# A change to a kernel

A Trainium2 kernel in raw Bass. Each change is traced through the code before it is run; then its result is given, and at the end why.

## The inputs

From the reference program:

~~~python
kernel_name = 'mk_seq_postln_d1_jaxref_r2_72dee5'
_drawn_inputs = setup_inputs
def setup_inputs(seed: int=0):
    np.random.seed(seed)
    _w = jnp.asarray
    def _L0_attn_setup():
        import jax, jax.numpy as jnp
        import numpy as np
        D_MODEL = 512
        NUM_HEADS = 16
        B, S = (1, 2048)
        key = jax.random.key(seed)
        kx, kq, kk, kv, ko = jax.random.split(key, 5)
        std = (1.0 / D_MODEL) ** 0.5
        def trunc(k):
            return std * jax.random.truncated_normal(k, -3.0, 3.0, (D_MODEL, D_MODEL), dtype=jnp.float32)
        return {'x': jax.random.normal(kx, (B, S, D_MODEL), dtype=jnp.float32), 'W_Q': trunc(kq), 'W_K': trunc(kk), 'W_V': trunc(kv), 'W_O': trunc(ko)}
    _L0_attn_in = _L0_attn_setup()
    def _L0_ffn_setup():
        import jax, jax.numpy as jnp
        import numpy as np
        B, S, D, E = (2, 1024, 512, 8)
        key = jax.random.key(seed)
        ks = jax.random.split(key, 5)
        x = jax.random.normal(ks[0], (B, S, D), dtype=jnp.float32)
        router_w = jax.random.normal(ks[1], (E, D), dtype=jnp.float32) * 0.02
        router_b = jnp.zeros((E,), dtype=jnp.float32)
        expert_w = jax.random.normal(ks[2], (E, D, D), dtype=jnp.float32) * 0.02
        expert_b = jnp.zeros((E, D), dtype=jnp.float32)
        return {'x': x, 'router_w': router_w, 'router_b': router_b, 'expert_w': expert_w, 'expert_b': expert_b}
    _L0_ffn_in = _L0_ffn_setup()
    _d = {'L0_attn_x': _L0_attn_in['x'], 'L0_attn_W_Q': _L0_attn_in['W_Q'], 'L0_attn_W_K': _L0_attn_in['W_K'], 'L0_attn_W_V': _L0_attn_in['W_V'], 'L0_attn_W_O': _L0_attn_in['W_O'], 'L0_ffn_router_w': _L0_ffn_in['router_w'], 'L0_ffn_router_b': _L0_ffn_in['router_b'], 'L0_ffn_expert_w': _L0_ffn_in['expert_w'], 'L0_ffn_expert_b': _L0_ffn_in['expert_b']}
    _x0 = _d['L0_attn_x']
    _d['L0_attn_x'] = jax.random.normal(jax.random.fold_in(jax.random.key(seed), 1), (8, 1024, 512), dtype=_x0.dtype)
    del _x0
    return _d
def setup_inputs(seed=0):
    import zlib
    import numpy as np
    out = dict(_drawn_inputs(seed))
    spreads = {'L0_ffn_router_b': (0.0, 0.1), 'L0_ffn_expert_b': (0.0, 0.347)}
    factors = {}
    for name, (base, spread) in spreads.items():
        noise = np.random.default_rng([zlib.crc32(name.encode()), seed]).standard_normal(out[name].shape)
        drawn = base * np.exp(spread * noise) if base else spread * noise
        out[name] = jnp.asarray(drawn.astype(out[name].dtype))
    for name, factor in factors.items():
        out[name] = (out[name] * factor).astype(out[name].dtype)
    return out
~~~

## The kernel

This version passes the check below. Parts that the changes do not touch are left out, as marked.

~~~python
from contextlib import ExitStack
import concourse.bass as bass
from concourse import mybir
F32 = mybir.dt.float32
F32R = mybir.dt.float32r
BF16 = mybir.dt.bfloat16
I32 = mybir.dt.int32
U32 = mybir.dt.uint32
ALU = mybir.AluOpType
ACT = mybir.ActivationFunctionType
AX = mybir.AxisListType
P = 128
BATCHES, SEQ, D = 8, 1024, 512
HEADS, DH = 16, 32
EXPERTS = 8
KT = D // P
UNITS = HEADS // 4
BANK = 512
HALVES = SEQ // BANK
ROWT = SEQ // P
# ... lines 21 to 25 left out
SETS = 3
# ... lines 27 to 36 left out
    def __init__(self, ctx, nc, name, per, first, before=0):
        self.sem, self.per = ctx.enter_context(nc.semaphore(name)), per
        self.first, self.before = first, before
    def at(self, loop, count):
        assert count + self.before + self.first > 0
        return loop * self.per + (count + self.before + self.first)
# ... lines 43 to 45 left out
def hold(eng, passed):
    eng.sem_inc(passed, 1)
def split_weights(nc, xt, xt_raw, x_t, w_qk_parts, w_vo_parts, wq_t, wk_t, wv_t, wo_t):
    with ExitStack() as ctx:
# ... lines 50 to 60 left out
        def _(sp):
            def load_x(k):
                sp.dma_start(xt_raw[:, k % 2, :], x_t[k * P:(k + 1) * P, 0:SEQ]).then_inc(x_in[k % 2], 16)
            for i, w in enumerate((wq_t, wk_t, wv_t, wo_t)):
                sp.dma_start(raw[i][:, :].rearrange("p (k n) -> p k n", k=KT),
# ... lines 66 to 75 left out
            for k in range(2, KT):
# ... lines 77 to 86 left out
        def _(act):
# ... lines 88 to 90 left out
            for k in range(KT):
# ... lines 92 to 94 left out
        def _(dve):
# ... lines 96 to 99 left out
            for k in range(KT):
# ... lines 101 to 103 left out
def attend(nc, region_end, xt, xt_raw, x_t, x_rows, router_w_t, router_b, w_qk_parts, w_vo, dispatched):
    with ExitStack() as ctx:
        def sb(name, shape, dt=F32):
            return ctx.enter_context(nc.sbuf_tensor(name, shape, dt))
        def sem(name):
            return ctx.enter_context(nc.semaphore(name))
        starting = []
        def signal(name, per, before=0, dma=False):
            starting.append(Signal(ctx, nc, name, per, 16 if dma else 1, before))
            return starting[-1]
        w_qk = sb("w_qk", [P, 2, 2, KT, P], F32R)
        q_st = [sb(f"q_stack{s}", [P, 4, SEQ], F32R) for s in range(SETS)]
        k_st = [sb(f"k_stack{s}", [P, 4, SEQ], F32R) for s in range(SETS)]
        v = sb("v", [P, ROWT, D])
        parts = sb("parts", [P, 2, 2, BANK], F32R)
# ... lines 119 to 124 stand in the diff
        neg_max = sb("neg_max", [4 * ROWT, P], F32R)
        ident = sb("ident", [P, P])
# ... lines 127 to 131 left out
        ones_f = sb("ones_f", [P, DH])
        rw = sb("rw", [P, KT, EXPERTS])
# ... lines 134 to 148 left out
        proj = [ctx.enter_context(nc.psum_tensor(f"proj{i}", [P, BANK], F32)) for i in range(2)]
        maxp = [ctx.enter_context(nc.psum_tensor(f"maxp{i}", [P, BANK], F32)) for i in range(2)]
        score = [ctx.enter_context(nc.psum_tensor(f"score{i}", [P, BANK], F32)) for i in range(2)]
        y_ps = ctx.enter_context(nc.psum_tensor("y_ps", [P, BANK], F32))
        den_ps = ctx.enter_context(nc.psum_tensor("den_ps", [P, BANK], F32))
        logit_ps = y_ps[:, 0:ROWT * EXPERTS].rearrange("p (t e) -> p t e", e=EXPERTS)
        rank_ps = den_ps[:, 0:ROWT * EXPERTS].rearrange("p (t e) -> p t e", e=EXPERTS)
        total_ps = den_ps[:, 64:64 + ROWT * EXPERTS].rearrange("p (t e) -> p t e", e=EXPERTS)
        NPROJ = UNITS * 2 * HALVES
        V_AHEAD = 6
        QUARTER = ROWT // HALVES
        JOBS = NPROJ + ROWT + UNITS + ROWT + ROWT
        AHEAD = 4 + V_AHEAD
        STILES = 4 * sum(1 + (t * P >= BANK) for t in range(ROWT))
        GROUPS = STILES // 4
        MAX_TILES = []
        for qb in range(ROWT):
            for j in range(1 + (qb * P >= BANK)):
                cols = min((qb + 1) * P - j * BANK, BANK)
                diag = cols - P if (qb + 1) * P <= (j + 1) * BANK else None
                for h in range(0, 4, min(BANK // cols, 4)):
                    MAX_TILES.append((qb, range(h, h + min(BANK // cols, 4)), j, cols, diag))
        MTILES = len(MAX_TILES)
        HALF0 = BANK // P
# ... lines 173 to 176 left out
        held_sp, held_pool, held_dve = sem("held_sp"), sem("held_pool"), sem("held_dve")
        xt_in = [signal(f"xt_in{i}", 2 * 16, dma=True) for i in range(2)]
        xt_high = signal("xt_high", KT)
        xt_low = signal("xt_low", KT)
# ... lines 181 to 189 left out
        max_ready = signal("max_ready", UNITS)
        neg_in = signal("neg_in", UNITS * 16, dma=True)
# ... lines 192 to 197 stand in the diff
        y_ready = signal("y_ready", UNITS * HALVES * QUARTER)
        wo_in = signal("wo_in", 16, dma=True)
# ... lines 200 to 204 left out
        var_ready = signal("var_ready", HALVES)
        rstd_ready = signal("rstd_ready", HALVES)
# ... lines 207 to 212 left out
        onehot_ready = signal("onehot_ready", 1)
        ranks_done = signal("ranks_done", 1)
# ... lines 215 to 222 stand in the diff
        AHEAD_JOBS = [("p", 0, 0), ("p", 0, 1), ("v", 0), ("v", 1), ("p", 0, 2), ("v", 2), ("p", 0, 3), ("v", 3),
                      ("v", 4), ("v", 5)]
# ... lines 225 to 227 left out
        job_names += [("o", i) for i in O_GROUP.values()] + CLOSING
# ... lines 229 to 231 left out
        def place_of(b, name):
            names = AHEAD_JOBS if b is None else last_names if isinstance(b, int) else job_names
            n = names.index(name)
            return n % 2, n // 2
        def wait_job(eng, b, sems, name):
            bank, n = place_of(b, name)
            s = sems[bank]
            eng.wait_ge(s.sem, s.early(n + 1) if b is None else s.at(b, n + 1))
            return proj[bank]
        def wait_last_batch(eng, b, sems):
            for s in sems:
                eng.wait_ge(s.sem, s.at(b, 0))
        def weighed(eng, b, n):
            eng.wait_ge(probs_used.sem, probs_used.at(b, n))
        def tile_turn(b, u):
            return 0 if b is None else (u - 1) % UNITS
        def stacked(eng, b, slot, tiles):
            s, count = stack_in[slot], tiles * STACK_GAIN
            eng.wait_ge(s.sem, s.early(count) if b is None else s.at(b, count))
        def max_bank(u, i):
            return (maxp + score)[i % 4] if u == 0 else maxp[i % 2]
        def column(kb, t):
            return max(kb * P - t * BANK, 0)
# ... lines 255 to 266 left out
        SCORE_GROUPS = [(t, kb) for t in range(HALVES) for kb in range((t + 1) * BANK // P)]
        assert len(SCORE_GROUPS) == GROUPS
        block = ctx.enter_context(nc.Block())
        def send_tile(sp, b, u, o, t):
            wait_job(sp, b, proj_free, ("p", u, 2 * o + t))
            if b is not None:
                hold(sp, held_sp)
            dst = (q_st, k_st)[o][u % SETS]
# ... lines 275 to 280 stand in the diff
                sp.sem_inc(s.sem, s.first)
            def load_w(u, o):
# ... lines 283 to 287 left out
            def load_wv(done):
                sp.dma_start(q_st[WV_SET][:, :, :].rearrange("p h n -> p (h n)").bitcast(F32), w_vo[0]).then_inc(done, 16)
            def send(b, u):
                for o in (Q, K):
                    for t in range(HALVES):
# ... lines 293 to 301 left out
            def one_pass(b, last):
                def load_x(tb):
                    hold(sp, held_sp)
# ... lines 305 to 307 left out
                hold(sp, held_sp)
                send(b, 1)
                hold(sp, held_sp)
                wait_last_batch(sp, b, proj_free)
                hold(sp, held_sp)
                for k in range(0 if last else 2):
                    load_xt(b + 1, k)
                wait_job(sp, b, proj_full, ("v", 6))
                hold(sp, held_sp)
                wait_job(sp, b, proj_full, ("v", 7))
                hold(sp, held_sp)
                send(b, 2)
                hold(sp, held_sp)
                weighed(sp, b, GROUPS)
                hold(sp, held_sp)
                send(b, 3)
                hold(sp, held_sp)
                weighed(sp, b, GROUPS * 2)
                sp.dma_start(q_st[WO_SET][:, :, :].rearrange("p h n -> p (h n)").bitcast(F32), w_vo[1]).then_inc(wo_in.sem, 16)
                if not last:
                    for k in range(2, KT):
                        hold(sp, held_sp)
                        sp.wait_ge(xt_high.sem, xt_high.at(b, k - 1))
                        hold(sp, held_sp)
                        sp.wait_ge(xt_low.sem, xt_low.at(b, k - 1))
                        hold(sp, held_sp)
                        load_xt(b + 1, k)
                    weighed(sp, b, GROUPS * 3)
                    load_wv(wv_in.sem)
                    hold(sp, held_sp)
                    sp.wait_ge(xt_high.sem, xt_high.at(b, KT))
                    hold(sp, held_sp)
                    sp.wait_ge(xt_low.sem, xt_low.at(b, KT))
# ... lines 341 to 345 left out
                if not last:
# ... lines 347 to 351 left out
        def _(pool):
# ... lines 353 to 358 left out
            def split_low(k, count):
                pool.wait_ge(xt_high.sem, count)
                nc.gpsimd.tensor_tensor(xt[:, LO, k, :], xt_raw[:, k % 2, :], xt[:, HI, k, :].bitcast(F32),
                                        ALU.subtract).then_inc(xt_low.sem, 1)
            link(nc.gpsimd.memset(ident[:, :], 0.0))
            link(nc.gpsimd.memset(ones_b[:, :], 1.0))
            link(nc.gpsimd.memset(ones_f[:, :], 1.0))
# ... lines 366 to 381 left out
            for s in range(SETS):
                link(nc.gpsimd.memset(k_st[s][3 * DH:3 * DH + 1, :, :].bitcast(F32), 1.0))
            link(nc.gpsimd.memset(rows[:, 0, 0:ID_COL], 0.0))
            link(nc.gpsimd.memset(rows[:, 0, ID_COL:ROW], float(NO_TOKEN)))
# ... lines 386 to 398 stand in the diff
                        pool.wait_ge(var_ready.sem, var_ready.at(b, half + 1))
                        nc.gpsimd.tensor_tensor(rstd[:, of], var_eps[:, of], half_neg[:, of], ALU.pow)\
                            .then_inc(rstd_ready.sem, 1)
                pool.wait_ge(dest_ready.sem, dest_ready.at(b, 1))
                hold(pool, held_pool)
# ... lines 404 to 412 left out
        def _(act):
            def split_high(k, count):
                act.wait_ge(xt_in[k % 2].sem, count)
                nc.scalar.activation(xt[:, HI, k, :], xt_raw[:, k % 2, :], ACT.Copy).then_inc(xt_high.sem, 1)
            def free_of(b, name):
                return proj_free[place_of(b, name)[0]].sem
            def high(b, u, i):
                o, t = divmod(i, HALVES)
                bank = wait_job(act, b, proj_full, ("p", u, i))
                if b is not None or o == K:
# ... lines 423 to 432 left out
            def one_pass(b, last):
                def negate(u):
# ... lines 435 to 437 left out
                        .then_inc(free_of(b, ("m", u)), 1)
                    wait_job(act, b, proj_free, ("m", u))
# ... lines 440 to 446 stand in the diff
                    if tb == 0:
                        act.wait_ge(y_ready.sem, y_ready.at(b, QUARTER * (UNITS * HALVES - 1)))
                    if tb >= QUARTER:
                        act.wait_ge(y_ready.sem, y_ready.at(b, QUARTER * (UNITS * HALVES - 1) + tb - QUARTER + 1))
# ... lines 451 to 461 left out
                negate(0)
                take_v(b, ROWT - 1)
# ... lines 464 to 470 stand in the diff
                                wait_job(act, b, proj_full, ("p", 3, 2))
                                wait_job(act, b, proj_full, ("p", 3, 3))
                            k = j // 2
                            split_high(k, xt_in[k % 2].at(b, 16 * (k // 2 + 1)))
# ... lines 475 to 480 stand in the diff
                            nc.scalar.activation(probs[:, 4 * (n % 2) + h, c:BANK], score[h % 2][:, c:BANK],
                                                 ACT.Exp, scale=SCALE).then_inc(exp_done.sem, 1)
# ... lines 483 to 489 stand in the diff
                        if u == UNITS - 1:
                            for tb in HIGH_GROUP.get(j, ()):
                                high_y(tb)
                copy_sums(2 * UNITS - 1)
                for name in CLOSING:
                    if name[0] == "v":
                        if name[1] < 2:
                            high_y(QUARTER + name[1])
                        if not last:
                            take_v(b, name[1])
                    if name[0] == "x":
                        tb = name[1]
                        bank = wait_job(act, b, proj_full, name)
                        nc.scalar.activation(probs[:, tb, :], bank[:, :], ACT.Copy).then_inc(free_of(b, name), 1)
                        if tb < 2:
                            high_y(QUARTER + 2 + tb)
                    if name[0] == "p" and not last:
# ... lines 507 to 516 left out
        def _(dve):
            def low(b, u, i):
                bank, _ = place_of(b, ("p", u, i))
                n = 4 * tile_turn(b, u) + i
                dve.wait_ge(part_high.sem, part_high.early(n + 1) if b is None else part_high.at(b, n + 1))
# ... lines 522 to 527 left out
            def one_pass(b, last):
                def reduce_tile(u, i):
                    qb, heads, j, cols, _ = MAX_TILES[i]
                    tiles = max_bank(u, i)[:, 0:len(heads) * cols].rearrange("p (h c) -> p h c", c=cols)
                    n = MTILES * u + i
                    dve.wait_ge(max_full.sem, max_full.at(b, n + 1))
                    nc.vector.tensor_reduce(tile_max[:, j, heads[0]:heads[-1] + 1, qb], tiles, AX.X, ALU.max)\
                        .then_inc(max_free[n % 2].sem, 1)
                def unit_max(u):
                    half = BANK // P
# ... lines 538 to 542 left out
                    nc.vector.tensor_copy(rm[:, :, 0:half], tile_max[:, 0, :, 0:half]).then_inc(max_step.sem, 1)
                    nc.vector.tensor_tensor(rm[:, :, half:ROWT], tile_max[:, 0, :, half:ROWT],
                                            tile_max[:, 1, :, half:ROWT], ALU.max).then_inc(max_ready.sem, 1)
                def y_of(n):
                    u, t = divmod(n, HALVES)
                    return rows[:, 4 * t:4 * t + 4, u * P:(u + 1) * P]
                def copy_y(n):
                    weighed(dve, b, GROUPS * (n // HALVES) + (HALF0 if n % HALVES == 0 else GROUPS))
                    if n == 0:
                        dve.wait_ge(scattered.sem, scattered.at(b, 0))
                    nc.vector.tensor_copy(y_of(n), y_ps[:, :].rearrange("p (t q) -> p t q", q=P))\
                        .then_inc(y_copied.sem, 1)
                def divide(n, tiles=range(QUARTER)):
                    for t in tiles:
                        cols, count = slice(t * P, (t + 1) * P), QUARTER * n + t + 1
                        if t == 0:
                            dve.wait_ge(sums_copied.sem, sums_copied.at(b, n + 1))
                            dve.wait_ge(y_copied.sem, y_copied.at(b, n + 1))
                        nc.vector.reciprocal(sums[:, cols], sums[:, cols]).then_inc(recip_done.sem, 1)
                        dve.wait_ge(recip_done.sem, recip_done.at(b, count))
                        nc.vector.tensor_tensor(y_of(n)[:, t, :], y_of(n)[:, t, :], sums[:, cols], ALU.mult)\
                            .then_inc(y_ready.sem, 1)
                def residual(tb):
                    bank = wait_job(dve, b, proj_full, ("o", tb))
                    dve.wait_ge(x_in_dma[tb % 2].sem, x_in_dma[tb % 2].at(b, 16 * (tb // 2 + 1)))
                    nc.vector.tensor_tensor(rows[:, tb, 0:D], bank[:, :], x_in[:, tb % 2, :], ALU.add)\
# ... lines 569 to 572 left out
                    hold(dve, held_dve)
                    nc.vector.bn_aggr(mv[:, tb, :], stats[:, tb, :]).then_inc(norm_step.sem, 1)
                def variance(half):
                    of = slice(QUARTER * half, QUARTER * (half + 1))
                    dve.wait_ge(norm_step.sem, norm_step.at(b, 2 * QUARTER * (half + 1)))
                    nc.vector.tensor_scalar(var_eps[:, of], mv[:, of, 1], EPS, None, ALU.add).then_inc(var_ready.sem, 1)
                def normalize(half):
                    dve.wait_ge(rstd_ready.sem, rstd_ready.at(b, half + 1))
                    for tb in range(QUARTER * half, QUARTER * (half + 1)):
# ... lines 582 to 587 left out
                        low(b, 1, name[2])
                unit_max(0)
                for u in range(UNITS):
                    for j in range(GROUPS):
                        if u and j == 0:
# ... lines 593 to 606 stand in the diff
                                low(b, u + 2, i)
                        for i in due[3:]:
                            reduce_tile(u + 1, i)
# ... lines 610 to 612 left out
                        if u < UNITS - 1 and j == 10:
                            divide(2 * u)
                        if u == UNITS - 1 and j in O_GROUP:
                            residual(O_GROUP[j])
                copy_y(2 * UNITS - 1)
                divide(2 * UNITS - 1)
                residual(QUARTER - 1)
                variance(0)
                normalize(0)
                for tb in range(QUARTER, ROWT):
# ... lines 623 to 626 left out
                for i in range(0 if last else 2):
# ... lines 628 to 638 left out
                link(nc.vector.tensor_scalar(token[:, :], token[:, :], float(SEQ), None, ALU.add))
                dve.wait_ge(logits_done.sem, logits_done.at(b, ROWT))
                link(nc.vector.tensor_tensor(pick[:, :, :], logit_ps, per_expert(rb[:, :]), ALU.add))
# ... lines 642 to 650 left out
                for i in range(2, 2 if last else 4):
                    low(b, 0, i)
                dve.wait_ge(exp_route.sem, exp_route.at(b, 1))
                link(nc.vector.tensor_reduce(small[:, 2, :], expo[:, :, :], AX.X, ALU.add))
# ... lines 655 to 658 left out
                for tb in range(ROWT):
                    dve.wait_ge(route_step.sem, route_step.at(b, step))
                    after = base[:, tb + 1, :] if tb + 1 < ROWT else region_end[:, :]
                    nc.vector.tensor_tensor(after, total_ps[:, tb, :], base[:, tb, :], ALU.add)\
# ... lines 663 to 665 left out
                link(nc.vector.tensor_tensor(base[:, :, :], rank_ps, base[:, :, :], ALU.add))
# ... lines 667 to 674 left out
        def _(pe):
# ... lines 676 to 684 left out
            def project(b, u, i, cs):
                o, t = divmod(i, HALVES)
                bank, _ = place_of(b, ("p", u, i))
                if 0 in cs:
                    begin(b, ("p", u, i))
                    if t == 0:
                        turn = tile_turn(b, u)
                        pe.wait_ge(w_in[o].sem, w_in[o].early(16) if b is None else w_in[o].at(b, 16 * turn))
                for c in cs:
                    k, (ws, xs) = c // 3, MM3[c % 3]
                    mm = nc.tensor.matmul(proj[bank][:, :], w_qk[:, o, ws, k, :], xt[:, xs, k, t * BANK:(t + 1) * BANK],
                                          start=c == 0, stop=c == 3 * KT - 1)
                if ALL[-1] in cs:
                    mm.then_inc(proj_full[bank].sem, 1)
            def values(b, tb, cs=ALL):
# ... lines 700 to 703 left out
                for c in cs:
                    k, (xs, ws) = c // 3, MM3[c % 3]
                    mm = nc.tensor.matmul(proj[bank][:, :], xt[:, xs, k, tb * P:(tb + 1) * P], wv[:, ws, k, :],
                                          start=c == 0, stop=c == 3 * KT - 1)
                if ALL[-1] in cs:
                    mm.then_inc(proj_full[bank].sem, 1)
# ... lines 710 to 717 left out
            def one_pass(b, last):
# ... lines 719 to 721 left out
                def max_tile(u, i):
                    qb, heads, j, cols, diag = MAX_TILES[i]
                    n = MTILES * u + i
                    bank = max_bank(u, i)
                    free = max_free[n % 2]
                    pe.wait_ge(free.sem, free.at(b, n // 2 if u else max(n // 2 - 1, 0)))
                    if n == 2:
                        pe.wait_ge(exp_done.sem, exp_done.at(b, 0))
                    for place, h in enumerate(heads):
                        to = min(place * cols + max(cols, 256), BANK)
                        mm = nc.tensor.matmul(bank[:, place * cols:to], q_st[u % SETS][0:3 * DH, h, qb * P:(qb + 1) * P],
                                              k_st[u % SETS][0:3 * DH, h, j * BANK:j * BANK + to - place * cols],
                                              start=True, stop=True, skip_group_check=True)
                    if diag is not None:
                        for place in range(len(heads)):
                            mm = nc.tensor.matmul(bank[:, place * cols + diag:place * cols + diag + P], ident_b[:, :], mask_qk[:, :],
                                                  start=False, stop=True, skip_group_check=True)
                    mm.then_inc(max_full.sem, 1)
                def score_tile(u, j, h):
                    t, kb = SCORE_GROUPS[j]
                    i = STILES * u + 4 * j + h
                    c = column(kb, t)
                    c0 = min(c, BANK - 256)
                    pe.wait_ge(exp_done.sem, exp_done.at(b, max(i - 1, 0)))
                    mm = nc.tensor.matmul(score[h % 2][:, c0:BANK], k_st[u % SETS][0:3 * DH + 1, h, kb * P:(kb + 1) * P],
                                          q_st[u % SETS][0:3 * DH + 1, h, t * BANK + c0:(t + 1) * BANK],
                                          start=True, stop=True)
                    if kb * P >= t * BANK:
# ... lines 750 to 774 stand in the diff
                    bank, full = begin(b, ("m", u))
                    nc.tensor.transpose(bank[0:4 * ROWT, 0:P], row_max[:, :], ident[:, :]).then_inc(full, 1)
                wo = q_st[WO_SET][:, :, :].rearrange("p (c k) (l n) -> p c (k l) n", c=2, n=D)
                def output(tb):
                    bank, full = begin(b, ("o", tb))
                    pe.wait_ge(y_low.sem, y_low.at(b, tb + 1))
                    for c in range(3 * UNITS):
                        g, (ys, ws) = c // 3, MM3[c % 3]
                        mm = nc.tensor.matmul(bank[:, :], parts[:, tb % 2, ys, g * P:(g + 1) * P], wo[:, ws, g, :],
                                              start=c == 0, stop=c == 3 * UNITS - 1)
                    mm.then_inc(full, 1)
                def turn(tb):
                    pe.wait_ge(normed.sem, normed.at(b, tb + 1))
                    bank, full = begin(b, ("x", tb))
                    for k in range(KT):
                        mm = nc.tensor.transpose(bank[:, k * P:(k + 1) * P], rows[:, tb, k * P:(k + 1) * P], ident[:, :])
                    mm.then_inc(full, 1)
                def logits(tb):
                    wait_job(pe, b, proj_free, ("x", tb))
                    if tb == 0:
                        pe.wait_ge(y_copied.sem, y_copied.at(b, UNITS * HALVES))
                        pe.wait_ge(sums_copied.sem, sums_copied.at(b, UNITS * HALVES))
                    for k in range(KT):
                        mm = nc.tensor.matmul(logit_ps[:, tb, :], probs[:, tb, k * P:(k + 1) * P], rw[:, k, :],
                                              start=k == 0, stop=k == KT - 1, skip_group_check=True)
                    mm.then_inc(logits_done.sem, 1)
# ... lines 801 to 813 left out
                for u in range(UNITS):
                    for j in range(GROUPS):
# ... lines 816 to 818 left out
                            stacks_ready(u + 1)
                        if j == 0:
# ... lines 821 to 831 stand in the diff
                            passed += share
                            upto = len(maxed) * passed // total
                            for i in maxed[laid:upto]:
                                max_tile(u + 1, i)
                            laid = upto
                        if u == 0 and j == 0:
# ... lines 838 to 851 stand in the diff
                closing = LAST_CLOSING if last else CLOSING
# ... lines 853 to 858 stand in the diff
                        project(b, 0, name[2], ALL)
                    else:
# ... lines 861 to 863 left out
                if last:
# ... lines 865 to 874 left out
def run_experts(nc, region_end, expert_w_t, expert_b, dispatched, unread, out):
    RING = 4
# ... lines 877 to 879 left out
    TABLE = STEPS + AHEAD
    with ExitStack() as ctx:
        def sb(name, shape, dt=F32):
            return ctx.enter_context(nc.sbuf_tensor(name, shape, dt))
        def sem(name):
            return ctx.enter_context(nc.semaphore(name))
        starting = []
        def signal(name, per=RING, before=0, first=RING, dma=False):
            starting.append(Signal(ctx, nc, name, per, 16 if dma else first, before))
            return starting[-1]
        weight = sb("weight", [P, 2, EXPERTS * KT * D], F32R)
        w_raw = sb("w_raw", [P, RAWS, KT * D])
# ... lines 892 to 919 left out
        work = sb("work", [P, 2, TABLE])
# ... lines 921 to 924 left out
        xt_ps = [ctx.enter_context(nc.psum_tensor(f"xt_ps{i}", [P, BANK], F32)) for i in range(2)]
        y_ps = [ctx.enter_context(nc.psum_tensor(f"ye_ps{i}", [P, BANK], F32)) for i in range(RING)]
# ... lines 927 to 939 left out
        held_sp, held_pool, held_dve = sem("held_sp2"), sem("held_pool2"), sem("held_dve2")
        got_in = [signal(f"got_in{i}", 16, 16 * (i < AHEAD), dma=True) for i in range(RING)]
        turned = signal("turned", before=1)
        xt_high = signal("xe_high", before=1)
# ... lines 944 to 953 left out
        def _(sp):
            for s in starting:
                sp.sem_inc(s.sem, s.first)
            def load(at, slot):
                hold(sp, held_sp)
                row = sp.value_load(start[0:1, at], min_val=0, max_val=SPARE)
                sp.dma_start(got[:, slot, :], dispatched[bass.ds(row, P), :]).then_inc(got_in[slot].sem, 16)
            for e in range(EXPERTS):
# ... lines 962 to 971 left out
                if e in (1, 2):
                    if e == 2:
                        sp.wait_ge(bias_low, 1)
                    half = slice((e - 1) * RING * D, e * RING * D)
# ... lines 976 to 1038 left out
        def _(act):
            def high(slot):
                nc.scalar.activation(xt[:, slot, HI, :], xt_ps[slot][:, :], ACT.Copy).then_inc(xt_high.sem, 1)
# ... lines 1042 to 1066 left out
        def _(dve):
# ... lines 1068 to 1102 left out
            for e in range(EXPERTS):
                if e == EXPERTS - 2:
                    dve.wait_ge(xt_high.sem, xt_high.early(1))
# ... lines 1106 to 1110 left out
                if e in (1, 2):
                    half = bias[0:2, (e - 1) * RING * D:e * RING * D]
                    dve.wait_ge(bias_high, e)
                    nc.vector.scalar_tensor_tensor(out=half, in0=half.bitcast(F32), scalar=minus_row[:, :],
                                                   in1=bias_raw, op0=ALU.mult, op1=ALU.add).then_inc(bias_low, 1)
            with dve.Fori(0, STEPS // RING) as i:
                for s in range(RING):
                    dve.wait_ge(xt_high.sem, xt_high.at(i, s + 1))
# ... lines 1119 to 1123 left out
                    nc.vector.scalar_tensor_tensor(out=y[:, s, :], in0=y_ps[s][:, :], scalar=got[:, s, W_COL:W_COL + 1],
                                                   in1=got[:, s, 0:D], op0=ALU.mult, op1=ALU.add).then_inc(summed.sem, 1)
# ... lines 1126 to 1131 left out
        def _(pe):
            def turn(slot, bank):
                for k in range(KT):
                    mm = nc.tensor.transpose(xt_ps[bank][:, k * P:(k + 1) * P], got[:, slot, k * P:(k + 1) * P],
                                             ident[:, :])
                mm.then_inc(turned.sem, 1)
# ... lines 1138 to 1142 left out
            with pe.Fori(0, STEPS // RING) as i:
                for s in range(RING):
# ... lines 1145 to 1152 left out
                    nc.tensor.matmul(y_ps[s][:, :], pick_bias[:, :], bias[:, bass.ds(e * D, D)], start=True, stop=False)
                    for c in range(3 * KT):
                        k, (xs, ws) = c // 3, MM3[c % 3]
                        mm = nc.tensor.matmul(y_ps[s][:, :], xt[:, s % 2, xs, k * P:(k + 1) * P],
                                              weight[:, ws, bass.ds(e * (KT * D) + k * D, D)],
                                              start=False, stop=c == 3 * KT - 1)
                    mm.then_inc(y_full.sem, 1)
# ... lines 1160 to 1162 left out
def run(nc, x_t, x_rows, wq_t, wk_t, wv_t, wo_t, router_w_t, router_b, expert_w_t, expert_b, out=None):
    w_qk_parts = nc.dram_tensor("w_qk_parts", [UNITS, 2, P, 2 * KT * P], F32).ap()
    w_vo_parts = nc.dram_tensor("w_vo_parts", [2, P, 2 * KT * D], F32).ap()
    dispatched = nc.dram_tensor("dispatched", [SPARE + P, ROW], F32).ap()
    unread = nc.dram_tensor("unread", [4 * P, ROW], F32).ap()
    with ExitStack() as ctx:
        region_end = ctx.enter_context(nc.sbuf_tensor("region_end", [P, EXPERTS], F32))
        with ExitStack() as attention:
            xt = attention.enter_context(nc.sbuf_tensor("xt", [P, 2, KT, SEQ], F32R))
# ... lines 1172 to 1174 left out
        if out is not None:
            run_experts(nc, region_end, expert_w_t, expert_b, dispatched, unread, out)
def kernel(**inputs):
    import numpy as np
    import concourse.bacc as bacc
# ... lines 1180 to 1182 left out
    def heads_innermost(w):
        return np.asarray(w).T.reshape(D, UNITS, 4, DH).transpose(0, 1, 3, 2).reshape(D, D)
    laid_out = {
# ... lines 1186 to 1192 left out
        "router_b": np.asarray(inputs["L0_ffn_router_b"]),
        "expert_w_t": np.asarray(inputs["L0_ffn_expert_w"]).transpose(0, 2, 1),
# ... lines 1195 to 1201 stand in the diff
    run(nc, out=out, **aps)
    result = run_bass_kernel_spmd(nc, [laid_out], core_ids=[0])
    return result.results[0]["out"].reshape(BATCHES, SEQ, D)
~~~

## The check

Each version is built for the chip and then run in the instruction-level simulator with its race detector on. The run must end, and the outputs must be finite and agree with the reference within bounds. A version can fail by a data race, a semaphore race, a deadlock, NaN or inf, wrong values, a read of memory that it has not written, or a refusal by the build. The simulator fills memory that was never written with NaN and refuses most reads of bytes that still belong to an earlier tile.

## Change 1, to the kernel above

~~~diff
--- before.py
+++ after.py
@@ -119,6 +119,7 @@
         probs = sb("probs", [P, 8, BANK])
         rows = sb("rows", [P, ROWT, ROW])
         x_in = xt_raw[:, :, 0:D]
+        key_sum = sb("key_sum", [P, 4, BANK])
         sums = sb("sums", [P, BANK])
         tile_max = sb("tile_max", [P, 2, 4, ROWT])
         row_max = sb("row_max", [P, 4 * ROWT])
@@ -192,6 +193,9 @@
         score_full = signal("score_full", UNITS * STILES)
         exp_done = signal("exp_done", UNITS * STILES)
         probs_used = signal("probs_used", UNITS * GROUPS)
+        added = signal("added", UNITS * GROUPS)
+        added_too = signal("added_too", GROUPS)
+        den_done = signal("den_done", UNITS * HALVES)
         y_copied = signal("y_copied", UNITS * HALVES)
         sums_copied = signal("sums_copied", UNITS * HALVES)
         recip_done = signal("recip_done", UNITS * HALVES * QUARTER)
@@ -215,8 +219,9 @@
         dest_ready = signal("dest_ready", 1)
         scattered = Signal(ctx, nc, "scattered", ROWT * 16, 16)
         OPENING = [("p", 1, 0), ("p", 1, 1), ("v", 6), ("p", 1, 2), ("p", 1, 3)]
-        O_GROUP = {8: 0, 9: 1, 10: 2}
-        HIGH_GROUP = {7: (0, 1), 8: (2,), 9: (3,)}
+        DEN_GROUP = 4, 0
+        O_GROUP = {9: 0, 10: 1, 11: 2}
+        HIGH_GROUP = {7: (0, 1), 9: (2,), 10: (3,)}
         CLOSING = [("o", 3), ("v", 0), ("v", 1), ("o", 4), ("x", 0), ("o", 5), ("x", 1), ("o", 6), ("x", 2), ("o", 7),
                    ("x", 3), ("p", 0, 0), ("p", 0, 1), ("v", 2), ("x", 4), ("x", 5), ("x", 6), ("x", 7),
                    ("p", 0, 2), ("p", 0, 3), ("v", 3), ("v", 4), ("v", 5)]
@@ -275,6 +280,23 @@
             for block_row, part in enumerate(((HI, HI, LO), (HI, LO, HI))[o]):
                 sp.dma_start(dst[DH * block_row:DH * (block_row + 1), :, t * BANK:(t + 1) * BANK].bitcast(F32),
                              parts[:, t, part, :].bitcast(F32)).then_inc(stack_in[t].sem, 16)
+        def add_up(eng, ops, b, u, j, heads, done, held):
+            t, kb = SCORE_GROUPS[j]
+            n = GROUPS * u + j
+            c, slot = column(kb, t), 4 * (n % 2)
+            new = probs[:, slot + heads.start:slot + heads.stop, c:BANK]
+            old = key_sum[:, heads, c:BANK]
+            if kb == 0:
+                eng.wait_ge(den_done.sem, den_done.at(b, HALVES * u + t))
+                hold(eng, held)
+                eng.wait_ge(exp_done.sem, exp_done.at(b, 4 * (n + 1)))
+                hold(eng, held)
+                ops.tensor_copy(old, new).then_inc(done.sem, 1)
+            else:
+                eng.wait_ge(done.sem, done.at(b, n if done is added else j))
+                hold(eng, held)
+                eng.wait_ge(exp_done.sem, exp_done.at(b, 4 * (n + 1)))
+                ops.tensor_tensor(old, old, new, ALU.add).then_inc(done.sem, 1)
         @block.sync
         def _(sp):
             for s in starting:
@@ -386,13 +408,22 @@
             nc.gpsimd.dma_start(dispatched[SPARE:SPARE + P, :], rows[:, 0, :]).then_inc(scattered.sem, 16)
             nc.gpsimd.memset(small[:, :, :], 0.0).then_inc(setup_done, 1)
             def one_pass(b, last):
-                for k in range(0 if last else KT):
-                    split_low(k, xt_high.at(b, k + 1))
-                for tb in range(ROWT):
+                def low_y(tb):
                     pool.wait_ge(y_high.sem, y_high.at(b, tb + 1))
                     nc.gpsimd.tensor_tensor(parts[:, tb % 2, LO, :], rows[:, tb, 0:D],
                                             parts[:, tb % 2, HI, :].bitcast(F32), ALU.subtract)\
                         .then_inc(y_low.sem, 1)
+                for u in range(UNITS):
+                    heads = slice(0, 4 if u < UNITS - 1 else 2)
+                    for j in range(GROUPS):
+                        add_up(pool, nc.gpsimd, b, u, j, heads, added, held_pool)
+                        if u == 2 and j in (2, 4, 6, 8) and not last:
+                            split_low(j // 2 - 1, xt_high.at(b, j // 2))
+                        if u == UNITS - 1:
+                            for tb in HIGH_GROUP.get(j, ()):
+                                low_y(tb)
+                for tb in range(QUARTER, ROWT):
+                    low_y(tb)
                     if tb in (QUARTER + 1, ROWT - 1):
                         half = 0 if tb < ROWT - 1 else 1
                         of = slice(QUARTER * half, QUARTER * (half + 1))
@@ -440,7 +471,7 @@
                     act.dma_start(q_st[u % SETS][3 * DH:3 * DH + 1, :, :].rearrange("p h (t c) -> p (h t) c", c=P).bitcast(F32),
                                   neg_max[:, :].bitcast(F32)).then_inc(neg_in.sem, 16)
                 def copy_sums(n):
-                    weighed(act, b, GROUPS * (n // HALVES) + (HALF0 if n % HALVES == 0 else GROUPS))
+                    act.wait_ge(den_done.sem, den_done.at(b, n + 1))
                     act.wait_ge(y_ready.sem, y_ready.at(b, QUARTER * n))
                     nc.scalar.activation(sums[:, :], den_ps[:, :], ACT.Copy).then_inc(sums_copied.sem, 1)
                 def high_y(tb):
@@ -464,7 +495,7 @@
                 act.wait_ge(logits_done.sem, logits_done.at(b, 0))
                 for u in range(UNITS):
                     for j, (t, kb) in enumerate(SCORE_GROUPS):
-                        if u and j == 0:
+                        if u and j == DEN_GROUP[1] + 1:
                             copy_sums(2 * u - 1)
                         if u == 2 and j in (1, 3, 5, 7) and not last:
                             if j == 1:
@@ -475,6 +506,9 @@
                         n = GROUPS * u + j
                         if n >= 2:
                             weighed(act, b, n - 1)
+                            act.wait_ge(added.sem, added.at(b, n - 1))
+                            if u == UNITS - 1 and j >= 2:
+                                act.wait_ge(added_too.sem, added_too.at(b, j - 1))
                         for h in range(4):
                             c = column(kb, t)
                             act.wait_ge(score_full.sem, score_full.at(b, 4 * n + h + 1))
@@ -483,7 +517,7 @@
                         if u + 2 < UNITS:
                             for i in tiles_made(j):
                                 high(b, u + 2, i)
-                        if j == HALF0:
+                        if j == DEN_GROUP[0] + 1:
                             copy_sums(2 * u)
                         if u + 1 < UNITS and j == MAX_GROUPS[u > 0][1]:
                             negate(u + 1)
@@ -593,14 +627,16 @@
                             copy_y(2 * u - 1)
                         if j == HALF0 + 1:
                             copy_y(2 * u)
-                            if u == UNITS - 1:
-                                divide(2 * u)
+                        if u == UNITS - 1:
+                            add_up(dve, nc.vector, b, u, j, slice(2, 4), added_too, held_dve)
+                        if u == UNITS - 1 and j == DEN_GROUP[0] + 2:
+                            divide(2 * u)
                         due = maxima(u, j)
                         for n, i in enumerate(due[0:3]):
                             reduce_tile(u + 1, i)
-                            if u and j < 4 and n == 1:
-                                divide(2 * u - 1, [j])
-                        if u == UNITS - 1 and j == 1:
+                            if u and 2 <= j < 6 and n == 1:
+                                divide(2 * u - 1, [j - 2])
+                        if u == UNITS - 1 and j == 2:
                             divide(2 * u - 1)
                         if u + 2 < UNITS and j:
                             for i in tiles_made(j - 1):
@@ -750,25 +786,31 @@
                         mm = nc.tensor.matmul(score[h % 2][:, c:c + P], ident_b[:, :], mask_kq[:, :],
                                               start=False, stop=True, skip_group_check=True)
                     mm.then_inc(score_full.sem, 1)
-                def weigh(u, j, sums_too):
+                def denominators(n):
+                    adds = GROUPS * (n // HALVES) + (HALF0 if n % HALVES == 0 else GROUPS)
+                    pe.wait_ge(sums_copied.sem, sums_copied.at(b, n))
+                    if n >= HALVES * (UNITS - 1):
+                        pe.wait_ge(added_too.sem, added_too.at(b, HALF0 if n % HALVES == 0 else GROUPS))
+                    pe.wait_ge(added.sem, added.at(b, adds))
+                    for h in range(4):
+                        mm = nc.tensor.matmul(den_ps[DH * h:DH * (h + 1), :], ones_f[:, :], key_sum[:, h, :],
+                                              start=True, stop=True, tile_position=(0, DH * h))
+                    mm.then_inc(den_done.sem, 1)
+                def weigh(u, j):
                     t, kb = SCORE_GROUPS[j]
                     n = GROUPS * u + j
                     last = kb == (t + 1) * BANK // P - 1
                     c = column(kb, t)
-                    half = HALVES * u + t
-                    if not sums_too:
-                        pe.wait_ge(exp_done.sem, exp_done.at(b, 4 * (n + 1)))
+                    pe.wait_ge(exp_done.sem, exp_done.at(b, 4 * (n + 1)))
                     if kb == 0:
-                        free = sums_copied if sums_too else y_copied
-                        pe.wait_ge(free.sem, free.at(b, half))
+                        pe.wait_ge(y_copied.sem, y_copied.at(b, HALVES * u + t))
                     for h in range(4):
                         head = 4 * u + h
-                        mm = nc.tensor.matmul((den_ps if sums_too else y_ps)[DH * h:DH * (h + 1), c:BANK],
-                                              ones_f[:, :] if sums_too else v[:, kb, head * DH:(head + 1) * DH],
+                        mm = nc.tensor.matmul(y_ps[DH * h:DH * (h + 1), c:BANK],
+                                              v[:, kb, head * DH:(head + 1) * DH],
                                               probs[:, 4 * (n % 2) + h, c:BANK], start=kb == 0, stop=last,
                                               tile_position=(0, DH * h), skip_group_check=True)
-                    if sums_too:
-                        mm.then_inc(probs_used.sem, 1)
+                    mm.then_inc(probs_used.sem, 1)
                 def transpose_max(u):
                     pe.wait_ge(max_step.sem, max_step.at(b, u + 1))
                     pe.wait_ge(max_ready.sem, max_ready.at(b, u + 1))
@@ -821,11 +863,8 @@
                             pe.wait_ge(neg_in.sem, neg_in.at(b, 16 * (u + 1)))
                         work = [(lambda p=p: project(b, u + 2, p // 3, third(p % 3)), 4) for p in made]
                         tile = [(lambda h=h: score_tile(u, j, h), 1) for h in range(4)]
-                        if j:
-                            sums, products = [[(lambda sums_too=s: weigh(u, j - 1, sums_too), 4)] for s in (True, False)]
-                        else:
-                            sums, products = [], []
-                        work = work[0:1] + tile[0:2] + products + tile[2:3] + work[1:2] + tile[3:4] + sums
+                        products = [(lambda: weigh(u, j - 1), 4)] if j else []
+                        work = work[0:1] + tile[0:2] + products + tile[2:3] + work[1:2] + tile[3:4]
                         total, passed, laid = sum(w for _, w in work), 0, 0
                         for do, share in work:
                             do()
@@ -838,14 +877,17 @@
                             wait_job(pe, b, proj_free, ("v", ROWT - 2))
                             wait_job(pe, b, proj_free, ("v", ROWT - 1))
                             pe.wait_ge(dest_ready.sem, dest_ready.at(b, 0))
+                        if u and j == DEN_GROUP[1]:
+                            denominators(2 * u - 1)
+                        if j == DEN_GROUP[0]:
+                            denominators(2 * u)
                         if u == UNITS - 1 and j in O_GROUP:
                             if j == min(O_GROUP):
                                 pe.wait_ge(wo_in.sem, wo_in.at(b, 16))
                             output(O_GROUP[j])
                         if u + 1 < UNITS and j == MAX_GROUPS[u > 0][1]:
                             transpose_max(u + 1)
-                    weigh(u, GROUPS - 1, False)
-                    weigh(u, GROUPS - 1, True)
+                    weigh(u, GROUPS - 1)
                 if not last:
                     pe.wait_ge(wv_in.sem, wv_in.at(b, 16))
                     pe.wait_ge(xt_low.sem, xt_low.at(b, KT))
@@ -853,6 +895,8 @@
                 for before, name in zip([("m", 0)] + closing, closing):
                     if name[0] == "o":
                         output(name[1])
+                        if name[1] == QUARTER - 1:
+                            denominators(2 * UNITS - 1)
                     elif name[0] == "v":
                         values(b, name[1])
                     elif name[0] == "p":
@@ -1195,7 +1239,7 @@
         "expert_b": np.asarray(inputs["L0_ffn_expert_b"]),
     }
     laid_out = {name: np.ascontiguousarray(a) for name, a in laid_out.items()}
-    nc = bacc.Bacc("TRN2", target_bir_lowering=False, num_devices=1)
+    nc = bacc.Bacc("TRN2", target_bir_lowering=False, num_devices=1, dynamic_dma_scratch_size=8192)
     aps = {name: nc.dram_tensor(name, a.shape, mybir.dt.from_np(a.dtype), kind="ExternalInput").ap()
            for name, a in laid_out.items()}
     out = nc.dram_tensor("out", [TOKENS, D], F32, kind="ExternalOutput").ap()
~~~

### Trace

1. The diff, in order.
- `key_sum` [P,4,512] F32: 8 KiB per partition.
- Semaphores `added` (48 per pass), `added_too` (12), `den_done` (8).
- `DEN_GROUP = 4, 0`; `O_GROUP` moves to 9..11; `HIGH_GROUP` moves to 7, 9, 10.
- `add_up` copies or adds `probs` into `key_sum`.
- Pool runs `add_up` for every group, with `split_low` and `low_y` threaded between.
- ACT: `copy_sums` waits on `den_done` and moves to j = 1 and j = 5; exps also wait on `added` and `added_too`.
- DVE: `add_up` for heads 2..3 at u = 3; divides shift.
- PE: `denominators(n)` writes `den_ps` from `key_sum`; `weigh` writes only `y_ps`.
- Builder: `dynamic_dma_scratch_size=8192`.

2. Space. `xt` 32 KiB, `xt_raw` 8 (two slots of SEQ), `w_qk` 8, `q_st` 48, `k_st` 48, `v` 16, `parts` 8, `probs` 16, `rows` a little above 16, `key_sum` 8, `sums` 2: about 210 KiB plus small tensors. The Trainium skill's SBUF page gives 224 active less 16 scratch. With an 8 KiB scratch, 216 remain, so the growth of 8 KiB is repaid exactly by the scratch cut. Some small tensors are left out, but the earlier version had to fit the same remainder in 208. Whether Pool's scatters fit the smaller descriptor scratch is not shown.

3. Which columns of `key_sum` are written? `SCORE_GROUPS` is t=0, kb 0..3 (j 0..3) and t=1, kb 0..7 (j 4..11). At kb = 0, `column` is 0 for both halves, so `ops.tensor_copy(old, new)` fills all 512 columns. At t=0, kb=2, c=256 and only 256..511 are added, the same range as exp writes. At t=1, kb=7, c=384. The matmul over 0..511 reads no unwritten column. At u=3 Pool writes heads 0..1 and DVE heads 2..3: disjoint and complete.

4. Counts. Pool makes 4*12 = 48 `added`; DVE 12 `added_too`; PE calls `denominators` at n=0 (u0 j4), 1 (u1 j0), 2, 3, 4, 5, 6 (u3 j4), and 7 after output(3): 8. All match `per`. `starting` presets them through SP. For n=6, `adds` = 36+4 = 40 and `added_too` 4; for n=7, 48 and 12.

5. Can Pool overwrite `key_sum` while PE still reads it? At u=1, j=0 it waits `den_done.at(b, 2)`, so denominators 0 and 1 are complete. At u=1, j=4 it waits 3. At next batch j=0 it waits the prior 8. DVE at u=3 waits 6 and 7. `den_done` rides on the last of four matmuls, and matmuls complete in order. Pool's u=2 writes to heads 2..3 precede DVE's through `added`, then PE, then `den_done`; DVE's precede the next batch's Pool writes through `added_too`. Between adds, `eng.wait_ge(done.sem, ...)` waits the immediately prior one: at u=3 j=5 that is 41 for Pool and 5 for DVE, both correct.

6. `probs` reuse. ACT group n writes slot n%2 after `added.at(b, n - 1)`, covering adds 0..n-2. At u=3 j=2, `added_too` 1 covers DVE add 0; at j=11, 10 covers adds 0..9. Groups j=0,1 of u=3 replace u=2 slots, which only Pool read. In the closing the ACT copy into `probs[:, tb, :]` follows `copy_sums(7)`, hence `den_done` 8, hence all 48 and 12 adds. The next batch's n=0,1 come after that too. This closes.

7. PSUM. `den_ps` is written with start=True over four column tiles, one quadrant each, N=512 in one bank. `pe.wait_ge(sums_copied.sem, sums_copied.at(b, n))` covers ACT's read of the previous half. The `rank_ps` and `total_ps` aliases are read by DVE before `dest_ready`, and PE waits `dest_ready.at(b, 0)` at u=0 j=0, before denominators(0) at j=4. `logits` waits for all eight `sums_copied`. `ones_f` is a [128,32] stationary operand already used by the old sums. Pool touches SBUF only.

8. `y_ps`. Each `weigh` now waits exp 4(n+1) itself, replacing the guard once held by the products call; kb = 0 waits `y_copied`. Its last matmul bears `probs_used`, so `copy_y` waiting 12u+4 sees a complete half.

9. Deadlock around ACT j=1 and j=5? Middle trip u=1: PE group 0 ends with denominators(1), needing added 12 and sums_copied 1. ACT at j=1 needs `den_done` 2 and y_ready 4; divide(0) ran at DVE j=10 of u=0. At j=5 ACT needs `den_done` 3 from PE group 4 and y_ready 8. DVE supplies divide(1) tiles 0..3 at j = 2..5 with `n == 1`; its j=5 maxima need only PE group 5, whose exps ACT has already issued. This asks for two due maxima in groups 4 and 5. `MAX_TILES` has 1+2+4+4+5+6+8+8 = 38 entries, but the body of `maxima` is left out, so their spread is not shown; 38 over at most 12 groups makes two or more per group natural.

10. Last unit. divide(5) at DVE j=2 needs copy_sums(5) at ACT j=1: y_ready 20, reached by divide(4) at u=2 j=10. PE denominators(6) in group 4 needs DVE adds 0..3, already behind. ACT j=5 copies; DVE j=6 divides to y_ready 28; ACT j=7 `high_y(0)` passes. Pool `low_y(0)` at j=7, output(0) at PE j=9, `high_y(2)` at ACT j=9, Pool `low_y(2)` after add 9. ACT group 11 needs `added` through j=9, issued before that `low_y`. Output(3) uses `low_y(3)` from j=10. It precedes denominators(7), whose `den_done` frees copy_sums(7), divide(7) and residual(3). No cycle appears.

11. Pool's `split_low`. It now sits at u=2, j=2,4,6,8 with k=0..3 and counts 1..4. SP's load of k=2 needs `xt_low` 1 (Pool j=2), used by ACT at j=5. The load of k=3 needs `xt_low` 2: Pool j=4, after `den_done` 5 from PE group 4, ahead of ACT j=7. All four are finished before SP reloads `xt_raw` as `x_in`. Pool's late start in the next batch waits only on the closing of the previous one, which does not need next-batch exps.

12. Values. Summing probabilities over key tiles first and over partitions by the ones matmul later equals the former denominator up to fp32 rounding order. Out-of-half causal columns are skipped just as before.

13. Weighing. The riskiest new access is `key_sum` handed among Pool, DVE and PE; `eng.wait_ge(den_done.sem, ...)` with PE's `added` and `added_too` waits closes it. Residual doubt lies in the unseen `maxima` spread and the smaller descriptor scratch. The forecast is a pass.

Verdict before the run: it passes the check (chance of passing: 82 in 100).

### Result

The version passed the check. It also gave the right result on a Trainium2 chip.

## Why change 1 passed

A near version deadlocked:

~~~text
DeadlockException: Deadlock detected!
simulate(): machine quiescent with 24 timeline(s) still parked — deadlock:
  Core 0: DVE waits for ACT, ACT waits for PE, PE waits for DVE.
  The program has branches, so an instruction said to be still to come may never run.
  Core 0: DVE is stuck at I-4205 (TensorTensor, kernel.py:299): exp_done (Sem137) is 167 and must be >= 169. ACT I-1428 (Activation, kernel.py:515) adds 1 on each pass of its loop, and ACT is stuck in that loop at I-2389; 383 more instructions would add to it.
  Core 0: ACT is stuck at I-2389 (Activation, kernel.py:515): score_full (Sem136) is 167 and must be >= 168. PE I-5617 (Matmult, kernel.py:786) 
~~~

From that version to this one:

~~~diff
--- before.py
+++ after.py
@@ -626,8 +626,8 @@
                         if u and j == 0:
                             copy_y(2 * u - 1)
+                        if j == HALF0 + 1:
+                            copy_y(2 * u)
                         if u == UNITS - 1:
                             add_up(dve, nc.vector, b, u, j, slice(2, 4), added_too, held_dve)
-                        if j == HALF0 + 1:
-                            copy_y(2 * u)
                         if u == UNITS - 1 and j == DEN_GROUP[0] + 2:
                             divide(2 * u)
~~~

The risky place is the DVE order at `u == UNITS - 1`, `j == 5`. The change gives DVE an `add_up` there, which waits `exp_done.at(b, 4 * (n + 1))`, that is, all four exps of its group. PE issues two score tiles of a group, then `weigh(u, j - 1)`, then the other two. At j = 5 that product is group 4, where kb is 0, so it waits `y_copied.at(b, 7)`, which only `copy_y(6)` on DVE supplies.

The near version puts `add_up` ahead of `copy_y(2 * u)`. Its message fits: group n = 41 needs 168 exps, and with the preset of 1 that is `exp_done` >= 169. It stood at 167. ACT wanted `score_full` 168, the third score of the group (4*41 + 3, plus 1), and it too stood at 167, two scores in. The PE wait is cut off in the message; from the code it is likely `y_copied`.

In the passing version `copy_y(2 * u)` comes first. It needs only `weighed` 40, the products through group 3, which PE issues during group 4. PE then passes `weigh(3, 4)`, the last two scores follow, ACT finishes, and `add_up` proceeds. The rule, from the code: an in-order engine must not wait on a result that needs its own later instruction.

The trace in hindsight. The forecast was right. Steps 9 and 10 decided it by walking the cross-engine waits. They followed `den_done`, `y_ready` and `added`, but never asked whether DVE reaches `copy_y(6)` before its `add_up` at j = 5. Step 8 noted the `y_copied` wait without testing that order, so the main risk was left open.

Step 6 is false in "which only Pool read": PE's `weigh` also reads those `probs` slots, and `weighed(act, b, n - 1)` guards that read.

Step 9 guessed the spread of `maxima`. Step 7's alias reads before `dest_ready` and step 11's `x_in` reload rested partly on left-out lines. The result settles the doubts about space, the smaller scratch and the `maxima` spread for this build and input; the chip result was right too.

To carry over. When a change adds a wait on a whole group's results to an in-order engine, check whether a producer needs, partway through that group, something this engine issues later, such as the `copy_y` that frees `y_ps`.
